# A change to a kernel

A Trainium2 kernel in Tile for eight cores. Each change is traced through the code before it is run; then its result is given, and at the end why.

## The inputs

From the reference program:

~~~python
kernel_name = 'mk_xattn_ffn_d2_seqx_r4_96589d'
~~~

The reference program's inputs, by name, type and shape, before any split over the cores:

~~~text
x: bfloat16 [4, 1024, 256]
ctx_1024: bfloat16 [4, 77, 256]
L0_xattn_Wq: bfloat16 [256, 256]
L0_xattn_bq: bfloat16 [256]
L0_xattn_Wk: bfloat16 [256, 256]
L0_xattn_bk: bfloat16 [256]
L0_xattn_Wv: bfloat16 [256, 256]
L0_xattn_bv: bfloat16 [256]
L0_xattn_Wo: bfloat16 [256, 256]
L0_xattn_bo: bfloat16 [256]
L0_ffn_gate: bfloat16 [256, 8]
L0_ffn_W1: bfloat16 [8, 256, 512]
L0_ffn_b1: bfloat16 [8, 512]
L0_ffn_W2: bfloat16 [8, 512, 256]
L0_ffn_b2: bfloat16 [8, 256]
L1_xattn_Wq: bfloat16 [256, 1024]
L1_xattn_Wk: bfloat16 [256, 1024]
L1_xattn_Wv: bfloat16 [256, 1024]
L1_xattn_Wo: bfloat16 [1024, 256]
L1_xattn_bo: bfloat16 [256]
L1_xattn_q_gamma: bfloat16 [64]
L1_xattn_q_beta: bfloat16 [64]
L1_xattn_k_gamma: bfloat16 [64]
L1_xattn_k_beta: bfloat16 [64]
L1_ffn_gate_w: bfloat16 [8, 256]
L1_ffn_w1: bfloat16 [8, 256, 1024]
L1_ffn_b1: bfloat16 [8, 1024]
L1_ffn_w2: bfloat16 [8, 1024, 256]
L1_ffn_b2: bfloat16 [8, 256]
~~~

## The kernel

This version passes the check below. Parts that the changes do not touch are left out, as marked.

~~~python
import concourse.bass as bass
import concourse.tile as tile
from concourse import mybir, replica_groups
from concourse.libnrt import PhysicalAddress
from contextlib import ExitStack
ACT = mybir.ActivationFunctionType
ALU = mybir.AluOpType
AX = mybir.AxisListType
F32 = mybir.dt.float32
BF = mybir.dt.bfloat16
GROUP = [list(range(8))]
def input_shard_spec():
    return {
        "x": (("core_a", "core_b"), "hbm", None),
        "ctx_1024": (("core_a", "core_b"), None, None),
    }
class Task:
    def __init__(self, gen, prio, after=(), lat=0.0):
        self.gen, self.prio, self.after, self.lat = gen, prio, list(after), lat
        self.ready, self.done = 0.0, None
def run_tasks(tasks):
    now = 0.0
    left = list(tasks)
    while left:
        best, soon = None, None
        for k in left:
            if any(a.done is None for a in k.after):
                continue
            r = max([k.ready] + [a.done + k.lat for a in k.after])
            if r <= now and (best is None or k.prio < best.prio):
                best = k
            if soon is None or r < soon:
                soon = r
        if best is None:
            now = soon
            continue
        try:
            pe, lat = next(best.gen)
            now += pe
            best.ready = now + lat
        except StopIteration:
            best.done = max(now, best.ready)
            left.remove(best)
def kernel(tc, ins, outs):
    nc = tc.nc
    out = outs[0]
    V, S, G, T = nc.vector, nc.scalar, nc.gpsimd, nc.tensor
    P = 128
    SC = 77
    with ExitStack() as es:
        cst = es.enter_context(tc.sbuf_pool(name="cst", bufs=1))
        wk = es.enter_context(tc.sbuf_pool(name="wk", bufs=2))
        xp = es.enter_context(tc.sbuf_pool(name="xp", bufs=4))
        hp = es.enter_context(tc.sbuf_pool(name="hp", bufs=3))
        p1 = es.enter_context(tc.psum_pool(name="p1", bufs=4))
        p2 = es.enter_context(tc.psum_pool(name="p2", bufs=2))
        pid = nc.partition_id()
        def loadw(name, src, shape, eng=nc.sync):
            t = cst.tile(shape, BF, name=name)
            eng.dma_start(out=t[:], in_=src)
            return t
        kd = "(k p) n -> p k n"
        ident = cst.tile([P, P], BF, name="ident")
        G.memset(ident[:], 0.0)
        G.affine_select(out=ident[:], in_=ident[:], compare_op=ALU.not_equal, fill=1.0, base=0,
                        pattern=[[-1, P]], channel_multiplier=1)
        xr = cst.tile([P, 4, 256], BF, name="xr", tag="xr")
        xv = ins["x"][0].rearrange("(h p t) d -> h p t d", h=2, t=2)
        nc.sync.dma_start(out=xr[:, 0:2], in_=xv[0])
        ctx = cst.tile([SC, 256], BF, name="ctx")
        nc.scalar.dma_start(out=ctx[:], in_=ins["ctx_1024"][0])
        nc.sync.dma_start(out=xr[:, 2:4], in_=xv[1])
        wk0 = loadw("wk0", ins["L0_xattn_Wk"].rearrange(kd, p=P), [P, 2, 256])
        wq0 = loadw("wq0", ins["L0_xattn_Wq"].rearrange(kd, p=P), [P, 2, 256])
        wv0 = loadw("wv0", ins["L0_xattn_Wv"].rearrange(kd, p=P), [P, 2, 256])
        rowa = cst.tile([4, P], BF, name="rowa")
        r2 = "(a b) -> a b"
        nc.sync.dma_start(out=rowa[0:2, :], in_=ins["L0_xattn_bq"].rearrange(r2, b=P))
        nc.sync.dma_start(out=rowa[2:4, :], in_=ins["L0_xattn_bk"].rearrange(r2, b=P))
        brow = cst.tile([P, 3, 256], BF, name="brow")
# ... lines 81 to 85 left out
        rows = cst.tile([104, P], BF, name="rows")
# ... lines 87 to 92 left out
        b2p = cst.tile([P, 2, 256], BF, name="b2p")
        V.memset(b2p[:], 0.0)
        g1r = cst.tile([P, 256], BF, name="g1r")
        V.memset(g1r[:], 0.0)
        nc.sync.dma_start(out=g1r[0:8, :], in_=ins["L1_ffn_gate_w"][:, :])
        wv1 = loadw("wv1", ins["L1_xattn_Wv"].rearrange(kd, p=P), [P, 2, 1024])
        wo0 = loadw("wo0", ins["L0_xattn_Wo"].rearrange(kd, p=P), [P, 2, 256])
        g0 = loadw("g0", ins["L0_ffn_gate"].rearrange(kd, p=P), [P, 2, 8])
        nc.sync.dma_start(out=b2p[0:8, 0, :], in_=ins["L0_ffn_b2"][:, :])
        nc.sync.dma_start(out=b2p[0:8, 1, :], in_=ins["L1_ffn_b2"][:, :])
        w10 = cst.tile([P, 8, 2, 512], BF, name="w10", tag="A")
        w20 = cst.tile([P, 8, 4, 256], BF, name="w20", tag="B")
        def load_ffn0(e):
            nc.sync.dma_start(out=w10[:, e:e + 2], in_=ins["L0_ffn_W1"][e:e + 2].rearrange("e (k p) n -> p e k n", p=P))
            nc.sync.dma_start(out=w20[:, e:e + 2], in_=ins["L0_ffn_W2"][e:e + 2].rearrange("e (k p) n -> p e k n", p=P))
        load_ffn0(0)
        w11 = cst.tile([P, 8, 2, 1024], BF, name="w11")
        w21 = cst.tile([P, 8, 8, 256], BF, name="w21")
        nhalf = cst.tile([P, 16], F32, name="nhalf")
        V.memset(nhalf[:], -0.5)
        ones = cst.tile([P, P], BF, name="ones")
        V.memset(ones[:], 1.0)
        mk8 = cst.tile([P, 8], BF, name="mk8")
        V.memset(mk8[:], 1.0)
        G.affine_select(out=mk8[:], in_=mk8[:], compare_op=ALU.is_ge, fill=0.0, base=0,
                        pattern=[[-16, 8]], channel_multiplier=1)
        G.affine_select(out=mk8[:], in_=mk8[:], compare_op=ALU.is_ge, fill=0.0, base=15,
                        pattern=[[16, 8]], channel_multiplier=-1)
        def rstd(var_ap, np_, n, scale=1.0, name="rs"):
            v = wk.tile([P, 16], F32, name=name + "v", tag="rsv", bufs=3)
            r = wk.tile([P, 16], F32, name=name, tag="rs", bufs=3)
            V.tensor_scalar(out=v[0:np_, 0:n], in0=var_ap, scalar1=scale, scalar2=1e-5, op0=ALU.mult, op1=ALU.add)
            G.tensor_tensor(out=r[0:np_, 0:n], in0=v[0:np_, 0:n], in1=nhalf[0:np_, 0:n], op=ALU.pow)
            return r
        def ln_half(xh, xT, name, xn=None):
            mv = wk.tile([P, 2, 2], F32, name="mv", tag="mv")
            for i in range(2):
                st = wk.tile([P, 6], F32, name="st", tag="st")
                V.bn_stats(out=st[:], in_=xh[:, i, :])
                V.bn_aggr(out=mv[:, i, :], in_=st[:])
            rs = rstd(mv[:, :, 1], P, 2)
            if xn is None:
                xn = wk.tile([P, 2, 256], BF, name="xn", tag="xn")
            for i in range(2):
                V.tensor_scalar(out=xn[:, i, :], in0=xh[:, i, :], scalar1=mv[:, i, 0:1],
                                scalar2=rs[:, i:i + 1], op0=ALU.subtract, op1=ALU.mult)
            yield 0.0, 3.0
            pt = p1.tile([P, 2, 256], BF, name="pt", tag="a")
            for k in range(2):
                for i in range(2):
                    T.transpose(pt[:, k, i * P:(i + 1) * P], xn[:, i, k * P:(k + 1) * P], ident[:])
            S.copy(out=xT[:], in_=pt[:])
            yield 0.25, 0.8
        def drain(g):
            for _ in g:
                pass
        blockA = ExitStack()
        stat = cst.tile([P, 2, 10], F32, name="stat")
        V.memset(stat[:], 1.0)
        peer = cst.tile([P, 2, 10], F32, name="peer")
        ccA = blockA.enter_context(tc.collective(replica_groups=GROUP, alternate_barrier_sems=True, shared_outs=[peer[:]], sems=1))
        xT0 = [wk.tile([P, 2, 256], BF, name=f"xT0{h}", tag="xT", bufs=4) for h in range(2)]
        lg = [ln_half(xr[:, 2 * h:2 * h + 2], xT0[h], "a0") for h in range(2)]
        next(lg[0])
        pc = p1.tile([P, 4], BF, name="pc", tag="a")
        T.transpose(pc[:], rowa[:], ident[0:4, 0:4])
        cols0 = cst.tile([P, 4], F32, name="cols0")
        pcx = p1.tile([P, 2, 80], BF, name="pcx", tag="a")
        for k in range(2):
            T.transpose(pcx[:, k, 0:SC], ctx[:, k * P:(k + 1) * P], ident[0:SC, 0:SC])
        cT = cst.tile([P, 2, SC], BF, name="cT")
        S.copy(out=cT[:], in_=pcx[:, :, 0:SC])
        S.copy(out=cols0[:], in_=pc[:])
        S.mul(out=cols0[:, 0:2], in_=cols0[:, 0:2], mul=0.25)
        next(lg[0])
        next(lg[1])
        cTr = cst.tile([P, 2, 17, SC], BF, name="cTr", tag="cTr")
        kbd = cst.tile([P, 2, 8, SC], BF, name="kbd", tag="kbd")
        for j in range(2):
            pk = p1.tile([P, SC], F32, name="pk", tag="a")
            for k in range(2):
                T.matmul(pk[:], lhsT=wk0[:, k, j * P:(j + 1) * P], rhs=cT[:, k, :], start=k == 0, stop=k == 1)
            kT = wk.tile([P, SC], BF, name="kT", tag="kT")
# ... lines 176 to 181 left out
        M = cst.tile([P, 10, 16], F32, name="M")
        G.memset(M[:], 1.0)
        G.affine_select(out=M[:], in_=M[:], compare_op=ALU.is_ge, fill=0.0, base=0,
                        pattern=[[128, 10], [-77, 16]], channel_multiplier=1)
        G.affine_select(out=M[:], in_=M[:], compare_op=ALU.is_ge, fill=0.0, base=76,
                        pattern=[[-128, 10], [77, 16]], channel_multiplier=-1)
        qT = wk.tile([P, 2, 512], BF, name="qT0", tag="tT", bufs=3)
        for j in range(2):
            pq = p1.tile([P, 512], F32, name="pq", tag="a")
# ... lines 191 to 195 left out
        NR = [128, 128, 128, 128, 104]
        E0a = cst.tile([P, 2, 5, 512], BF, name="E0", tag="Z")
        E0 = [E0a[:, j] for j in range(2)]
        for j in range(2):
            for t in range(5):
                n = NR[t]
                c = j * 5 + t
                ps = p1.tile([P, 512], F32, name="ps", tag="a")
# ... lines 204 to 212 left out
        for arm in tc.SwitchCoreId([mybir.EngineType.Pool], n=128):
# ... lines 214 to 218 left out
        with tc.manual_schedule(engines={mybir.EngineType.SP}):
            V.tensor_copy(out=w10[0:1, 2, 0, 0:1], in_=peer[0:1, 0, 0:1])
            load_ffn0(2)
            wq1 = loadw("wq1", ins["L1_xattn_Wq"].rearrange(kd, p=P), [P, 2, 1024])
            load_ffn0(4)
            load_ffn0(6)
            wo1 = loadw("wo1", ins["L1_xattn_Wo"].rearrange(kd, p=P), [P, 8, 256])
            for e in range(8):
                nc.sync.dma_start(out=w11[:, e], in_=ins["L1_ffn_w1"][e].rearrange("(k p) n -> p k n", p=P))
                nc.sync.dma_start(out=w21[:, e], in_=ins["L1_ffn_w2"][e].rearrange("(k p) n -> p k n", p=P))
        vbd = cst.tile([P, 2, 5, P], BF, name="vbd")
        G.memset(vbd[:, :, 4, :], 0.0)
        for t in range(5):
            n = NR[t]
            pv = p1.tile([P, 256], F32, name="pv", tag="a")
# ... lines 234 to 240 left out
        gm = cst.tile([P, 10], F32, name="gm")
        V.tensor_tensor(out=gm[:], in0=stat[:, 0], in1=peer[:, 0], op=ALU.min)
        dd = cst.tile([P, 2, 10], F32, name="dd")
        V.tensor_tensor(out=dd[:, 0], in0=gm[:], in1=stat[:, 0], op=ALU.subtract)
        V.tensor_tensor(out=dd[:, 1], in0=gm[:], in1=peer[:, 0], op=ALU.subtract)
        S.activation(out=dd[:], in_=dd[:], func=ACT.Exp)
        den = cst.tile([P, 2, 10], F32, name="den")
        V.tensor_tensor(out=den[:, 0], in0=dd[:, 0], in1=stat[:, 1], op=ALU.mult)
        V.tensor_tensor(out=den[:, 1], in0=dd[:, 1], in1=peer[:, 1], op=ALU.mult)
        V.tensor_tensor(out=den[:, 0], in0=den[:, 0], in1=den[:, 1], op=ALU.add)
        V.reciprocal(out=den[:, 0], in_=den[:, 0])
        V.tensor_tensor(out=dd[:, 0], in0=dd[:, 0], in1=den[:, 0], op=ALU.mult)
        for j in range(2):
            V.tensor_tensor(out=vbd[:, j], in0=vbd[:, j], in1=dd[:, 0, j * 5:j * 5 + 5, None].broadcast_to((P, 5, P)), op=ALU.mult)
        aT0 = wk.tile([P, 2, 512], BF, name="aT0", tag="tT", bufs=3)
        for j in range(2):
            pa_ = p1.tile([P, 512], F32, name="pa", tag="a")
# ... lines 258 to 264 left out
        x1 = [xp.tile([P, 2, 256], F32, name=f"x1{h}", tag="xs") for h in range(2)]
        for h in range(2):
            po = p1.tile([P, 2, 256], F32, name="po", tag="a")
# ... lines 268 to 273 left out
        kbd1 = cst.tile([P, 8, 2, SC], BF, name="kbd1", tag="kbd")
        G.memset(kbd1[:], 0.0)
        NT1 = [128] * 9 + [80]
        lo = [(i * P) // SC for i in range(10)]
        hi = [min(15, (i * P + 127) // SC) for i in range(10)]
        vbd1 = cst.tile([P, 10, 3, 65], BF, name="vbd1")
        cols = cst.tile([P, 104], F32, name="cols")
        g1 = cst.tile([P, 2, 8], BF, name="g1")
        def ctx_side():
            pc = p1.tile([P, 104], BF, name="pc1", tag="a")
            T.transpose(pc[:], rows[:], ident[0:104, 0:104])
            S.copy(out=cols[:], in_=pc[:])
            S.mul(out=cols[:, 98:100], in_=cols[:, 98:100], mul=0.125)
            pg = p1.tile([P, 2, P], BF, name="pg", tag="a")
            for k in range(2):
                T.transpose(pg[:, k, :], g1r[:, k * P:(k + 1) * P], ident[:])
            V.tensor_copy(out=g1[:], in_=pg[:, :, 0:8])
            yield 0.1, 0.2
            kn = wk.tile([P, 16, 64], BF, name="kn", tag="qn")
            kc = hp.tile([SC, 16, 64], BF, name="kc", tag="h")
            ksq = wk.tile([SC, 16, 64], BF, name="ksq", tag="sq", bufs=1)
            km = cst.tile([SC, 16], F32, name="km")
            pk1 = [p1.tile([SC, 512], F32, name="pk1", tag="a") for _ in range(2)]
            for n in range(2):
                for k in range(2):
                    T.matmul(pk1[n][:], lhsT=cT[:, k, :], rhs=wk1[:, k, n * 512:(n + 1) * 512], start=k == 0, stop=k == 1)
            for n in range(2):
                hv = pk1[n][:].rearrange("p (h d) -> p h d", d=64)
                m_ = km[:, n * 8:n * 8 + 8]
                V.reduce_sum(out=m_, in_=hv, axis=AX.X)
                V.tensor_scalar(out=m_, in0=m_, scalar1=1.0 / 64, scalar2=None, op0=ALU.mult)
                V.tensor_tensor(out=kc[:, n * 8:n * 8 + 8], in0=hv, in1=m_[:, :, None].broadcast_to((SC, 8, 64)), op=ALU.subtract)
            S.activation(out=ksq[:], in_=kc[:], func=ACT.Square)
            ks = cst.tile([SC, 16], F32, name="ks")
            V.reduce_sum(out=ks[:], in_=ksq[:], axis=AX.X)
            krs = rstd(ks[:], SC, 16, scale=1.0 / 64, name="krs")
            V.tensor_tensor(out=kn[0:SC], in0=kc[:], in1=krs[0:SC, :, None].broadcast_to((SC, 16, 64)), op=ALU.mult)
            for i in range(10):
                n, nh = NT1[i], hi[i] - lo[i] + 1
                pv = p1.tile([P, 3, 64], F32, name="pv1", tag="a")
                for k in range(2):
                    T.matmul(pv[0:n, 0:nh, :], lhsT=cTr[:, k].rearrange("p h s -> p (h s)")[:, i * P:i * P + n],
                             rhs=wv1[:, k, lo[i] * 64:(hi[i] + 1) * 64], start=k == 0, stop=k == 1)
                G.tensor_copy(out=vbd1[:, i, 0:nh, 64], in_=M[:, i, lo[i]:hi[i] + 1])
                V.tensor_tensor(out=vbd1[0:n, i, 0:nh, 0:64], in0=pv[0:n, 0:nh, :],
                                in1=M[0:n, i, lo[i]:hi[i] + 1, None].broadcast_to((n, nh, 64)), op=ALU.mult)
                yield 0.2, 0.1
            pkt = p1.tile([P, 8, SC + 1], BF, name="pkt", tag="a")
            for c in range(8):
                T.transpose(pkt[:, c, 0:SC], kn[0:SC].rearrange("p h d -> p (h d)")[:, c * P:(c + 1) * P], ident[0:SC, 0:SC])
            for hh in range(2):
                r = slice(hh * 64, hh * 64 + 64)
                S.activation(out=kbd1[r, :, hh, :], in_=pkt[r, :, 0:SC], func=ACT.Identity,
                             bias=cols[r, 99:100], scale=cols[r, 98:99])
            yield 0.5, 1.0
            for k in range(2):
                wm = wk.tile([P, 16], F32, name="wm", tag="wm")
                wv = wq1[:, k, :].rearrange("p (h d) -> p h d", h=16)
                V.reduce_sum(out=wm[:], in_=wv, axis=AX.X)
                V.tensor_scalar(out=wm[:], in0=wm[:], scalar1=1.0 / 64, scalar2=None, op0=ALU.mult)
                G.tensor_tensor(out=wv, in0=wv, in1=wm[:, :, None].broadcast_to((P, 16, 64)), op=ALU.subtract)
                yield 0.0, 1.5
        gb = [cst.tile([P, 2, P], BF, name=f"gb{h}") for h in range(2)]
        for h in range(2):
            G.memset(gb[h][:], 0.0)
        def softmax_gate(xT, g):
            pl = p1.tile([P, 2, 8], F32, name="pl", tag="a")
            for i in range(2):
                for k in range(2):
                    T.matmul(pl[:, i, :], lhsT=xT[:, k, i * P:(i + 1) * P], rhs=g[:, k, :], start=k == 0, stop=k == 1)
            m8 = wk.tile([P, 2, 8], F32, name="m8", tag="m8")
            for i in range(2):
                V.max(out=m8[:, i, :], in_=pl[:, i, :])
            pr_ = wk.tile([P, 2, 8], F32, name="prb", tag="prb")
            V.tensor_tensor(out=pr_[:], in0=pl[:], in1=m8[:, :, 0:1].broadcast_to((P, 2, 8)), op=ALU.subtract)
            S.activation(out=pr_[:], in_=pr_[:], func=ACT.Exp)
            return pl, m8, pr_
        def gates0(xT, h, Gt):
            pl, m8, pr_ = softmax_gate(xT, g0)
            mk = wk.tile([P, 2, 8], F32, name="mk0", tag="mk0")
            V.tensor_tensor(out=mk[:], in0=pl[:], in1=m8[:, :, 1:2].broadcast_to((P, 2, 8)), op=ALU.is_ge)
            sm = wk.tile([P, 2], F32, name="sm", tag="sm")
# ... lines 356 to 364 left out
        gTs = [cst.tile([P, 2, P], BF, name=f"gT{h}") for h in range(2)]
        def expert_cols(h):
            pgt = p1.tile([P, 2, P], BF, name="pgt", tag="a")
            for i in range(2):
                T.transpose(pgt[:, i, :], gb[h][:, i, :], ident[:])
            S.copy(out=gTs[h][:], in_=pgt[:])
        def prelude0(h):
            yield from ln_half(x1[h], xT1[h], "f")
            gates0(xT1[h], h, G0[h])
            yield 0.2, 2.5
            expert_cols(h)
            yield 0.15, 0.5
            pb = p1.tile([P, 2, 256], F32, name="pb", tag="a")
            for i in range(2):
                T.matmul(pb[:, i, :], lhsT=gTs[h][:, i, :], rhs=b2p[:, 0, :], start=True, stop=True)
            V.tensor_tensor(out=x2[h][:], in0=pb[:], in1=x1[h][:], op=ALU.add)
            yield 0.25, 0.3
        def ffn(xTs, h_, w1, w2, cb, nh, Gt, accs):
            xT, acc = xTs[h_], accs[h_]
            prev = None
            py = None
            for e in range(9):
                ht = hp.tile([P, nh, 256], BF, name="h", tag="h") if e < 8 else None
                for i2 in range(4 if e == 8 else max(4, nh // 2)):
                    if e < 8 and i2 < nh // 2:
                        ph = p2.tile([P, 2, 256], F32, name="ph", tag="up")
                        for u in range(2):
                            i = i2 * 2 + u
                            for k in range(2):
                                T.matmul(ph[:, u, :], lhsT=w1[:, e, k, i * P:(i + 1) * P], rhs=xT[:, k, :], start=k == 0, stop=k == 1)
                        for u in range(2):
                            i = i2 * 2 + u
                            S.activation(out=ht[:, i, :], in_=ph[:, u, :], func=ACT.Relu, bias=cols[:, cb + e * nh + i:cb + e * nh + i + 1])
                        yield 0.46, 0.0
                    if prev is not None:
                        pe_, ph_ = prev
                        i, part = i2 // 2, i2 % 2
                        if i2 == 0:
                            py = p2.tile([P, 2, 256], F32, name="py", tag="dn")
                        for k in range(part * nh // 2, (part + 1) * nh // 2):
                            T.matmul(py[:, i, :], lhsT=ph_[:, k, i * P:(i + 1) * P], rhs=w2[:, pe_, k, :], start=k == 0, stop=k == nh - 1)
                        if part == 1:
                            V.scalar_tensor_tensor(out=acc[:, i, :], in0=py[:, i, :], scalar=Gt[:, i, pe_:pe_ + 1], in1=acc[:, i, :],
                                                   op0=ALU.mult, op1=ALU.add)
                        yield 0.11 * nh / 2, 0.0
                prev = (e, ht)
        HB = [(0, 6), (6, 12), (12, 16)]
        def attn1(h_, i, lat):
            xh, xT2_ = x2[h_], xT2[h_]
            if i == 0:
                yield from ln_half(xh, xT2_, "a1")
            qn = wk.tile([P, 16, 64], BF, name="qn", tag="qn")
            sq = wk.tile([P, 16, 64], BF, name="sq", tag="sq", bufs=1)
            qv = wk.tile([P, 16], F32, name="qv", tag="qv")
            pqs = []
            for n in range(2):
                pq = p1.tile([P, 8, 64], F32, name="pq1", tag="a")
                for k in range(2):
                    T.matmul(pq[:], lhsT=xT2_[:, k, i * P:(i + 1) * P], rhs=wq1[:, k, n * 512:(n + 1) * 512], start=k == 0, stop=k == 1)
                S.activation(out=sq[:, n * 8:n * 8 + 8], in_=pq[:], func=ACT.Square)
                V.reduce_sum(out=qv[:, n * 8:n * 8 + 8], in_=sq[:, n * 8:n * 8 + 8], axis=AX.X)
                pqs.append(pq)
            qrs = rstd(qv[:], P, 16, scale=1.0 / 64, name="qrs")
            for n in range(2):
                V.tensor_tensor(out=qn[:, n * 8:n * 8 + 8], in0=pqs[n][:], in1=qrs[:, n * 8:n * 8 + 8, None].broadcast_to((P, 8, 64)), op=ALU.mult)
            yield 1.0, 6.5 * lat
            pqt = p1.tile([P, 8, P], BF, name="pqt", tag="a")
            for c in range(8):
                T.transpose(pqt[:, c, :], qn[:].rearrange("p h d -> p (h d)")[:, c * P:(c + 1) * P], ident[:])
            qTt = wk.tile([P, 8, P], BF, name="qTt", tag="tT", bufs=3)
            S.activation(out=qTt[:], in_=pqt[:], func=ACT.Identity, bias=cols[:, 97:98], scale=cols[:, 96:97])
            yield 0.5, 1.3 * lat
            E = wk.tile([P, 16, SC], BF, name="E", tag="E")
            mx = wk.tile([P, 16], F32, name="mxh", tag="mxh")
            for (h0, h1) in HB:
                nh = h1 - h0
                psc = p1.tile([P, 6, SC], F32, name="psc", tag="a")
                for c in range(h0 // 2, h1 // 2):
                    T.matmul(psc[:, c * 2 - h0:c * 2 - h0 + 2, :], lhsT=qTt[:, c, :], rhs=kbd1[:, c], start=True, stop=True)
                V.reduce_max(out=mx[:, h0:h1], in_=psc[:, 0:nh, :], axis=AX.X)
                sc = wk.tile([P, 6, SC], F32, name="sc", tag="sc", bufs=3)
                V.tensor_tensor(out=sc[:, 0:nh], in0=psc[:, 0:nh, :], in1=mx[:, h0:h1, None].broadcast_to((P, nh, SC)), op=ALU.subtract)
                S.activation(out=E[:, h0:h1, :], in_=sc[:, 0:nh], func=ACT.Exp)
                yield 0.3, 0.1
            yield 0.0, 2.2 * lat
            ET = wk.tile([P, 10, P], BF, name="ET", tag="ET")
            Ef = E[:].rearrange("p h s -> p (h s)")
            for (a, b) in ((0, 5), (5, 10)):
                pet = p1.tile([P, 5, P], BF, name="pet", tag="a")
# ... lines 454 to 458 left out
                else:
                    S.copy(out=ET[:, a:b - 1, :], in_=pet[:, 0:b - a - 1, :])
                    S.copy(out=ET[0:nlast, b - 1, :], in_=pet[0:nlast, b - a - 1, :])
                yield 0.3, 0.1
            yield 0.0, 1.0 * lat
            an = wk.tile([P, 16, 64], BF, name="an", tag="qn")
            rc = wk.tile([P, 16], F32, name="rc", tag="rc")
# ... lines 466 to 468 left out
            for h in range(16):
                if h == HB[bi][0]:
                    pav = p1.tile([P, 6, 65], F32, name="pav", tag="a")
# ... lines 472 to 484 left out
            pat = p1.tile([P, 8, P], BF, name="pat", tag="a")
            for c in range(8):
                T.transpose(pat[:, c, :], an[:].rearrange("p h d -> p (h d)")[:, c * P:(c + 1) * P], ident[:])
            aT = wk.tile([P, 8, P], BF, name="aT", tag="tT", bufs=3)
            S.copy(out=aT[:], in_=pat[:])
            yield 0.5, 1.3 * lat
            po = p1.tile([P, 256], F32, name="po1", tag="a")
            for k in range(8):
# ... lines 493 to 497 left out
            def __init__(self, make):
                self.make = make
            def __missing__(self, k):
                self[k] = self.make(k)
                return self[k]
        def half_T(n):
            return Lazy(lambda h: wk.tile([P, 2, 256], BF, name=f"{n}{h}", tag="xT", bufs=4))
        def half_x(n):
            return Lazy(lambda h: xp.tile([P, 2, 256], F32, name=f"{n}{h}", tag="xs"))
        xT1, xT2, xT3 = half_T("xT1"), half_T("xT2"), half_T("xT3")
        x2, x3 = half_x("x2"), half_x("x3")
        G0 = [cst.tile([P, 2, 8], F32, name=f"G0{h}") for h in range(2)]
        P0 = [Task(prelude0(h), 1 + 0.1 * h) for h in range(2)]
        C = Task(ctx_side(), 3)
        F0 = [Task(ffn(xT1, h, w10, w20, 0, 4, G0[h], x2), 10 + h, [P0[h]]) for h in range(2)]
        A1 = []
        for h in range(2):
            t0 = Task(attn1(h, 0, 1.2), 2 + 0.1 * h, [F0[h], C] + ([A1[0][0]] if h else []), lat=0.4)
            t1 = Task(attn1(h, 1, 1.2), 2.05 + 0.1 * h, [F0[h], C] + ([A1[0][1]] if h else []), lat=4.5)
            A1.append((t0, t1))
        NB, NO = 11, 3
        F16 = mybir.dt.float16
        I32 = mybir.dt.int32
        ixp = cst.tile([P, NB * P + 512], F16, name="ixp", tag="cTr")
        iota = ixp[:, 0:NB * P]
        posB = ixp[:, NB * P:]
        idf = cst.tile([P, P], F16, name="idf")
        i8 = cst.tile([P, 8], F32, name="i8")
        c8 = cst.tile([P, 2, 8], F32, name="c8")
        pcol = cst.tile([P, NB], F32, name="pcol")
        xn3 = cst.tile([P, 4, 256], BF, name="xn3", tag="xr")
        mk1_ = cst.tile([P, 4, 8], F32, name="mk1_")
        rk = cst.tile([P, 4, 8], F32, name="rk")
        rka = cst.tile([P, 4, 8], F32, name="rka")
        cb = cst.tile([P, 2, 8], BF, name="cb")
        cn = cst.tile([P, 2, 2, 8], F32, name="cn")
        wtok = cst.tile([P, 4], F32, name="wtok")
        late = {}
        def consts1():
            G.iota(iota, pattern=[[1, NB * P]], base=0, channel_multiplier=0, allow_small_or_imprecise_dtypes=True)
            G.iota(i8[:], pattern=[[1, 8]], base=0, channel_multiplier=0, allow_small_or_imprecise_dtypes=True)
            G.iota(c8[:, 0, :], pattern=[[P, 8]], base=0, channel_multiplier=0, allow_small_or_imprecise_dtypes=True)
            G.iota(c8[:, 1, :], pattern=[[-P, 8]], base=896, channel_multiplier=0, allow_small_or_imprecise_dtypes=True)
            G.iota(pcol[:], pattern=[[P, NB]], base=0, channel_multiplier=1, allow_small_or_imprecise_dtypes=True)
            G.tensor_copy(out=idf[:], in_=ident[:])
            for h in range(2):
                G.memset(gb[h][:], 0.0)
            tri = cst.tile([P, P], BF, name="tri")
            G.affine_select(out=tri[:], in_=ones[:], compare_op=ALU.is_ge, fill=0.0, base=-1,
                            pattern=[[1, P]], channel_multiplier=-1)
            late["tri"] = tri
            ltm = cst.tile([P, 15], F32, name="ltm")
            G.memset(ltm[:], 0.0)
            G.memset(ltm[:, 0:7], 1.0)
            lt = cst.tile([P, 8], F32, name="lt")
            G.tensor_copy(out=lt[:], in_=ltm[:, bass.ds(7 - pid, 8)])
            late["lt"] = lt
            cum = cst.tile([P, 4, 16], F32, name="cum")
            G.memset(cum[:], 0.0)
            late["cum"] = cum
            yield 0.0, 0.0
        def open_late():
            cev = cst.tile([P, 8, 8], F32, name="cev")
            a = cst.tile([P, 8, 4, 256], BF, name="allf", tag="B")
            G.memset(a[:], 0.0)
            late["cev"], late["allf"] = cev, a
            late["cc"] = es.enter_context(tc.collective(replica_groups=GROUP, alternate_barrier_sems=True,
                                                        shared_outs=[cev[:], a[:]], sems=5))
            yield 0.0, 0.0
        def prelude1(h):
            yield from ln_half(x3[h], xT3[h], "f", xn3[:, 2 * h:2 * h + 2])
            r = slice(2 * h, 2 * h + 2)
            pl, m8, pr_ = softmax_gate(xT3[h], g1)
            ix = wk.tile([P, 2, 8], mybir.dt.uint32, name="ix", tag="ix")
            for i in range(2):
                V.max_index(out=ix[:, i, :], in_max=m8[:, i, :], in_values=pl[:, i, :])
            ixf = wk.tile([P, 2], F32, name="ixf", tag="ixf")
            V.tensor_copy(out=ixf[:], in_=ix[:, :, 0])
            V.tensor_tensor(out=mk1_[:, r], in0=i8[:, None, :].broadcast_to((P, 2, 8)),
                            in1=ixf[:, :, None].broadcast_to((P, 2, 8)), op=ALU.is_equal)
            late["pr", h] = pr_
            V.tensor_tensor(out=cb[:, h], in0=mk1_[:, 2 * h], in1=mk1_[:, 2 * h + 1], op=ALU.add)
            yield 0.2, 1.0
            pcn = p1.tile([P, 2, 8], F32, name="pcn", tag="a")
            T.matmul(pcn[:, 0], lhsT=late["tri"][:], rhs=cb[:, h], start=True, stop=True)
            T.matmul(pcn[:, 1], lhsT=ones[:], rhs=cb[:, h], start=True, stop=True)
            V.tensor_copy(out=cn[:, h], in_=pcn[:])
            if h == 0:
                V.tensor_copy(out=rk[:, 0], in_=cn[:, 0, 0])
            else:
                V.tensor_tensor(out=rk[:, 2], in0=cn[:, 1, 0], in1=cn[:, 0, 1], op=ALU.add)
            V.tensor_tensor(out=rk[:, 2 * h + 1], in0=rk[:, 2 * h], in1=mk1_[:, 2 * h], op=ALU.add)
            V.tensor_tensor(out=rka[:, r], in0=rk[:, r], in1=c8[:, None, 0, :].broadcast_to((P, 2, 8)), op=ALU.add)
            yield 0.1, 0.5
        def route():
            cum = late["cum"]
            nt = cst.tile([P, 8], F32, name="nt")
            V.tensor_tensor(out=nt[:], in0=cn[:, 0, 1], in1=cn[:, 1, 1], op=ALU.add)
            nb = cst.tile([P, 8], F32, name="nb")
# ... lines 597 to 601 left out
            dv = cst.tile([P, 8], F32, name="dv")
            V.scalar_tensor_tensor(out=dv[:], in0=cum[:, 3, 7:15], scalar=128.0, in1=c8[:, 1, :], op0=ALU.mult, op1=ALU.add)
            ge = cst.tile([P, 4, 8], F32, name="ge")
# ... lines 605 to 608 left out
            pos = cst.tile([P, 4], F32, name="pos")
            V.reduce_sum(out=pos[:], in_=ge[:], axis=AX.X)
            py_ = cst.tile([P, 4 * NB * P + NB * 256], BF, name="py_", tag="A")
            PG = py_[:, 0:4 * NB * P].rearrange("p (t s) -> p t s", t=4)
# ... lines 613 to 616 left out
            eo = cst.tile([P, NO], F32, name="eo")
            tmp = cst.tile([P, NO, 8], F32, name="tmp")
# ... lines 619 to 621 left out
            ei = cst.tile([P, NO], I32, name="ei")
            V.tensor_scalar(out=ei[:], in0=eo[:], scalar1=7.0, scalar2=None, op0=ALU.min)
            late["ei"] = ei
            posh = cst.tile([P, 4], F16, name="posh")
# ... lines 626 to 628 left out
        zz = cst.tile([P, P], BF, name="zz")
        G.memset(zz[:], 0.0)
        bo = cst.tile([P, NO, 8], F32, name="bo")
        stage = {}
        def load_over(j):
            ei = late["ei"]
            ev = nc.values_load(ei[0:1, j:j + 1], engines=[mybir.EngineType.SP, mybir.EngineType.Pool], min_val=0, max_val=7)
            s1 = cst.tile([P, 2, 1024], BF, name=f"s1{j}", tag=["wk1", "wq1", "wk1"][j])
            s2 = cst.tile([P, 8, 256], BF, name=f"s2{j}", tag=["wv1", "wo1", "wv1"][j])
            nc.sync.dma_start(out=s1[:], in_=ins["L1_ffn_w1"][bass.ds(ev, 1)].rearrange("e (k p) n -> p (e k) n", p=P))
            nc.sync.dma_start(out=s2[:], in_=ins["L1_ffn_w2"][bass.ds(ev, 1)].rearrange("e (k p) n -> p (e k) n", p=P))
            G.tensor_copy(out=bo[:, j, :], in_=cols[:, 32:96].rearrange("p (e i) -> p e i", e=8)[:, bass.ds(ev, 1), :].rearrange("p e i -> p (e i)"))
            stage[j] = (s1, s2)
        def sparse_ffn():
            PG, y = late["PG"], late["y"]
            xs = cst.tile([P, 2, NB * P], BF, name="xs", tag="Z")
            n_ = 0
            for (a, b) in ((0, 4), (4, 8), (8, 11)):
                for k in range(2):
                    pg_ = p1.tile([P, 512], F32, name="pgx", tag="a")
# ... lines 649 to 659 left out
            ppos = p1.tile([P, 512], F32, name="ppos", tag="a")
# ... lines 661 to 664 left out
            acc = [p1.tile([P, 2, 256], F32, name=f"acc{u}", tag="a") for u in range(2)]
# ... lines 666 to 671 left out
            def back(blk, last):
                PT = wk.tile([P, 512], BF, name="PT", tag="PT")
                V.tensor_scalar(out=PT[:], in0=posB, scalar1=pcol[:, blk:blk + 1], scalar2=None, op0=ALU.is_equal)
                for t in range(4):
                    T.matmul(acc[t // 2][:, t % 2, :], lhsT=PT[:, t * P:(t + 1) * P], rhs=y[:, blk, :], start=False, stop=last and t % 2 == 1)
            def down(blk, ht):
                w2 = w21[:, blk] if blk < 8 else stage[blk - 8][1]
                py = p2.tile([P, 256], F32, name="pyb", tag="dn")
                for k in range(8):
                    T.matmul(py[:], lhsT=ht[:, k, :], rhs=w2[:, k, :], start=k == 0, stop=k == 7)
                V.tensor_copy(out=y[:, blk, :], in_=py[:])
            prev, prev2 = None, None
            for blk in order:
# ... lines 685 to 687 left out
                ht = hp.tile([P, 8, P], BF, name="hs", tag="h")
                for q in range(2):
                    ph = p2.tile([P, 4, P], F32, name="phs", tag="up")
# ... lines 691 to 713 left out
        def count():
            cc, cev = late["cc"], late["cev"]
            cnt = cst.tile([P, 8], F32, name="cnt")
            V.tensor_tensor(out=cnt[:], in0=cn[:, 0, 1], in1=cn[:, 1, 1], op=ALU.add)
            inc = cc.remote_dma_broadcast_einops(cev[:], cnt[:], remote_sem=cc.sems[0], repeat="R p f -> S p R f")
            cc.wait_inc(cc.sems[0], inc, acquire=[cev[:]], expected_ns=20000)
            yield 0.0, 20.0
            V.tensor_tensor(out=cev[:], in0=cev[:], in1=late["lt"][:, :, None].broadcast_to((P, 8, 8)), op=ALU.mult)
            offs = cst.tile([P, 8], F32, name="offs")
            V.reduce_sum(out=offs[:], in_=cev[:].rearrange("p r e -> p e r"), axis=AX.X)
            kk = cst.tile([P, 4, 8], F32, name="kk")
            V.tensor_tensor(out=kk[:], in0=rk[:], in1=offs[:, None, :].broadcast_to((P, 4, 8)), op=ALU.add)
            V.tensor_scalar(out=kk[:], in0=kk[:], scalar1=640.0, scalar2=None, op0=ALU.is_lt)
            V.tensor_tensor(out=kk[:], in0=kk[:], in1=mk1_[:], op=ALU.mult)
            kp = cst.tile([P, 4], F32, name="kp")
            V.reduce_sum(out=kp[:], in_=kk[:], axis=AX.X)
            V.tensor_tensor(out=wtok[:], in0=wtok[:], in1=kp[:], op=ALU.mult)
            yield 0.0, 0.1
        def side1(h):
            V.reduce_sum(out=wtok[:, 2 * h:2 * h + 2], in_=late["pr", h][:], axis=AX.X)
            V.reciprocal(out=wtok[:, 2 * h:2 * h + 2], in_=wtok[:, 2 * h:2 * h + 2])
            V.tensor_copy(out=gb[h][:, :, 0:8], in_=mk1_[:, 2 * h:2 * h + 2])
            expert_cols(h)
            yield 0.1, 0.1
        def send(t):
            a, cc = late["allf"], late["cc"]
            V.scalar_tensor_tensor(out=a[:, 0, t, :], in0=late["acc"][t // 2][:, t % 2, :], scalar=wtok[:, t:t + 1], in1=x3[t // 2][:, t % 2, :],
                                   op0=ALU.mult, op1=ALU.add)
            for arm in tc.SwitchCoreId([mybir.EngineType.Pool], n=128):
                me = arm.logical % 8
                base = arm.logical - me
                root = me_of[base]
                if me:
                    m = replica_groups.get_dma_mask_from_physical(arm.pa.phys, root.phys)
                    cc.remote_dma(a[:, me, t, :], a[:, 0, t, :], remote_sem=cc.sems[1 + t],
                                  pid=root.pnc, routing_id=root.rid, dma_engine_mask=m)
                else:
                    tot = sum(replica_groups.get_dma_mask_from_physical(me_of[base + r].phys, arm.pa.phys).bit_count() for r in range(1, 8))
                    cc.wait_inc(cc.sems[1 + t], tot, acquire=[a[:, :, t, :]])
            nc.sync.dma_start(out=out[:, :, :].rearrange("b (c h p t) d -> h t p (b c) d", c=2, h=2, t=2)[t // 2][t % 2],
                              in_=a[:, :, t, :])
            yield 0.0, 0.0
        K1 = Task(consts1(), 4, [F0[0], C])
        P1 = [Task(prelude1(h), 1 + 0.1 * h, [*A1[h], K1], lat=0.4) for h in range(2)]
        OL = Task(open_late(), 0, [F0[1]])
        RT = Task(route(), 1.3, [*P1, OL])
        FF = Task(sparse_ffn(), 12, [RT])
        SI = [Task(side1(h), 6, [P1[h]]) for h in range(2)]
        FF.after += SI
        CN = Task(count(), 7, [RT, OL, *SI])
        SD = [Task(send(t), 20 + t, [FF, CN]) for t in range(4)]
        run_tasks([*P0, C, *F0, *A1[0], *A1[1], K1, *P1, OL, RT, CN, FF, *SI, *SD])
~~~

## The check

Each version is built for the chip and then run in the instruction-level simulator with its race detector on. The run must end, and the outputs must be finite and agree with the reference within bounds. A version can fail by a data race, a semaphore race, a deadlock, NaN or inf, wrong values, a read of memory that it has not written, or a refusal by the build. The simulator fills memory that was never written with NaN and refuses most reads of bytes that still belong to an earlier tile. Tile gives a tile its slot at its first write; tiles of one tag take their slots in the order in which the code first writes them, while other ready work may be reordered; a deadlock over slots is found when the kernel is built. The race detector takes semaphore waits and drains, with what follows from them, as order. Queue order serves between TensorE's matmuls and transposes, except in the row-tile case below; on another engine it does not order a compute instruction's write after an earlier compute instruction's read, whatever the distance. It also counts as data races, when nothing orders them, two engines on one PSUM bank and 32-partition quadrant, reads included; two matmuls from different row tiles of one tiling mode into one bank and quadrant; and two Pool instructions in which different Q7 cores both read or both write the same 16 partitions, the cores being counted from each operand's start partition. A wait on an engine's compute instruction covers its earlier compute instructions. Most reads of SBUF or PSUM bytes last written under another tensor's name are refused, padding included.

## Change 1, to the kernel above

~~~diff
--- before.py
+++ after.py
@@ -70,9 +70,13 @@
         ctx = cst.tile([SC, 256], BF, name="ctx")
         nc.scalar.dma_start(out=ctx[:], in_=ins["ctx_1024"][0])
         nc.sync.dma_start(out=xr[:, 2:4], in_=xv[1])
-        wk0 = loadw("wk0", ins["L0_xattn_Wk"].rearrange(kd, p=P), [P, 2, 256])
-        wq0 = loadw("wq0", ins["L0_xattn_Wq"].rearrange(kd, p=P), [P, 2, 256])
-        wv0 = loadw("wv0", ins["L0_xattn_Wv"].rearrange(kd, p=P), [P, 2, 256])
+        w0 = cst.tile([P, 4, 2, 256], BF, name="w0", tag="W0")
+        wk0 = w0[:, 0]
+        nc.sync.dma_start(out=wk0, in_=ins["L0_xattn_Wk"].rearrange(kd, p=P))
+        wq0 = w0[:, 1]
+        nc.sync.dma_start(out=wq0, in_=ins["L0_xattn_Wq"].rearrange(kd, p=P))
+        wv0 = w0[:, 2]
+        nc.sync.dma_start(out=wv0, in_=ins["L0_xattn_Wv"].rearrange(kd, p=P))
         rowa = cst.tile([4, P], BF, name="rowa")
         r2 = "(a b) -> a b"
         nc.sync.dma_start(out=rowa[0:2, :], in_=ins["L0_xattn_bq"].rearrange(r2, b=P))
@@ -96,7 +100,8 @@
         V.memset(g1r[:], 0.0)
         nc.sync.dma_start(out=g1r[0:8, :], in_=ins["L1_ffn_gate_w"][:, :])
         wv1 = loadw("wv1", ins["L1_xattn_Wv"].rearrange(kd, p=P), [P, 2, 1024])
-        wo0 = loadw("wo0", ins["L0_xattn_Wo"].rearrange(kd, p=P), [P, 2, 256])
+        wo0 = w0[:, 3]
+        nc.sync.dma_start(out=wo0, in_=ins["L0_xattn_Wo"].rearrange(kd, p=P))
         g0 = loadw("g0", ins["L0_ffn_gate"].rearrange(kd, p=P), [P, 2, 8])
         nc.sync.dma_start(out=b2p[0:8, 0, :], in_=ins["L0_ffn_b2"][:, :])
         nc.sync.dma_start(out=b2p[0:8, 1, :], in_=ins["L1_ffn_b2"][:, :])
@@ -146,6 +151,13 @@
         def drain(g):
             for _ in g:
                 pass
+        wrm = wk.tile([P, 512], BF, name="wrm", tag="tT", bufs=2)
+        V.memset(wrm[:], 0.0)
+        def warm(n):
+            pw = p2.tile([P, 512], F32, name="pw", tag="up")
+            for _ in range(n):
+                T.matmul(pw[:], lhsT=wrm[:, 0:P], rhs=wrm[:], start=True, stop=True)
+        warm(9)
         blockA = ExitStack()
         stat = cst.tile([P, 2, 10], F32, name="stat")
         V.memset(stat[:], 1.0)
@@ -185,7 +197,7 @@
                         pattern=[[128, 10], [-77, 16]], channel_multiplier=1)
         G.affine_select(out=M[:], in_=M[:], compare_op=ALU.is_ge, fill=0.0, base=76,
                         pattern=[[-128, 10], [77, 16]], channel_multiplier=-1)
-        qT = wk.tile([P, 2, 512], BF, name="qT0", tag="tT", bufs=3)
+        qT = wk.tile([P, 2, 512], BF, name="qT0", tag="tT", bufs=2)
         for j in range(2):
             pq = p1.tile([P, 512], F32, name="pq", tag="a")
             for h in range(2):
@@ -219,14 +231,15 @@
         with tc.manual_schedule(engines={mybir.EngineType.SP}):
             V.tensor_copy(out=w10[0:1, 2, 0, 0:1], in_=peer[0:1, 0, 0:1])
             load_ffn0(2)
-            wq1 = loadw("wq1", ins["L1_xattn_Wq"].rearrange(kd, p=P), [P, 2, 1024])
             load_ffn0(4)
             load_ffn0(6)
+            wq1 = loadw("wq1", ins["L1_xattn_Wq"].rearrange(kd, p=P), [P, 2, 1024])
             wo1 = loadw("wo1", ins["L1_xattn_Wo"].rearrange(kd, p=P), [P, 8, 256])
             for e in range(8):
                 nc.sync.dma_start(out=w11[:, e], in_=ins["L1_ffn_w1"][e].rearrange("(k p) n -> p k n", p=P))
                 nc.sync.dma_start(out=w21[:, e], in_=ins["L1_ffn_w2"][e].rearrange("(k p) n -> p k n", p=P))
-        vbd = cst.tile([P, 2, 5, P], BF, name="vbd")
+        warm(8)
+        vbd = cst.tile([P, 2, 5, P], BF, name="vbd", tag="vbd")
         G.memset(vbd[:, :, 4, :], 0.0)
         for t in range(5):
             n = NR[t]
@@ -252,7 +265,7 @@
         V.tensor_tensor(out=dd[:, 0], in0=dd[:, 0], in1=den[:, 0], op=ALU.mult)
         for j in range(2):
             V.tensor_tensor(out=vbd[:, j], in0=vbd[:, j], in1=dd[:, 0, j * 5:j * 5 + 5, None].broadcast_to((P, 5, P)), op=ALU.mult)
-        aT0 = wk.tile([P, 2, 512], BF, name="aT0", tag="tT", bufs=3)
+        aT0 = wk.tile([P, 2, 512], BF, name="aT0", tag="tT", bufs=2)
         for j in range(2):
             pa_ = p1.tile([P, 512], F32, name="pa", tag="a")
             for t in range(5):
@@ -276,7 +289,14 @@
         NT1 = [128] * 9 + [80]
         lo = [(i * P) // SC for i in range(10)]
         hi = [min(15, (i * P + 127) // SC) for i in range(10)]
-        vbd1 = cst.tile([P, 10, 3, 65], BF, name="vbd1")
+        vbd1 = cst.tile([P, 10, 3, 65], BF, name="vbd1", tag="vbd")
+        bk = cst.tile([P, 16, SC], F32, name="bk", tag="W0")
+        brep = cst.tile([P, P], BF, name="brep")
+        sel2 = cst.tile([P, 2], BF, name="sel2")
+        G.memset(sel2[:], 0.0)
+        G.memset(sel2[0:64, 0:1], 1.0)
+        G.memset(sel2[64:128, 1:2], 1.0)
+        HB = [(0, 6), (6, 12), (12, 16)]
         cols = cst.tile([P, 104], F32, name="cols")
         g1 = cst.tile([P, 2, 8], BF, name="g1")
         def ctx_side():
@@ -289,9 +309,9 @@
                 T.transpose(pg[:, k, :], g1r[:, k * P:(k + 1) * P], ident[:])
             V.tensor_copy(out=g1[:], in_=pg[:, :, 0:8])
             yield 0.1, 0.2
-            kn = wk.tile([P, 16, 64], BF, name="kn", tag="qn")
+            kn = wk.tile([P, 16, 64], BF, name="kn", tag="an")
             kc = hp.tile([SC, 16, 64], BF, name="kc", tag="h")
-            ksq = wk.tile([SC, 16, 64], BF, name="ksq", tag="sq", bufs=1)
+            ksq = hp.tile([SC, 16, 64], BF, name="ksq", tag="h")
             km = cst.tile([SC, 16], F32, name="km")
             pk1 = [p1.tile([SC, 512], F32, name="pk1", tag="a") for _ in range(2)]
             for n in range(2):
@@ -326,6 +346,13 @@
                 S.activation(out=kbd1[r, :, hh, :], in_=pkt[r, :, 0:SC], func=ACT.Identity,
                              bias=cols[r, 99:100], scale=cols[r, 98:99])
             yield 0.5, 1.0
+            V.tensor_copy(out=brep[:], in_=cols[:, 97:98].broadcast_to((P, P)))
+            for (h0, h1) in HB:
+                pb_ = p1.tile([P, 6, SC], F32, name="pbk", tag="a")
+                for c in range(h0 // 2, h1 // 2):
+                    T.matmul(pb_[:, c * 2 - h0:c * 2 - h0 + 2, :], lhsT=brep[:], rhs=kbd1[:, c], start=True, stop=True)
+                S.copy(out=bk[:, h0:h1], in_=pb_[:, 0:h1 - h0, :])
+            yield 0.6, 0.0
             for k in range(2):
                 wm = wk.tile([P, 16], F32, name="wm", tag="wm")
                 wv = wq1[:, k, :].rearrange("p (h d) -> p h d", h=16)
@@ -408,42 +435,47 @@
                                                    op0=ALU.mult, op1=ALU.add)
                         yield 0.11 * nh / 2, 0.0
                 prev = (e, ht)
-        HB = [(0, 6), (6, 12), (12, 16)]
+        qTh, qrs = {}, {}
+        def attn1_q(h):
+            yield from ln_half(x2[h], xT2[h], "a1")
+            qT1 = wk.tile([P, 8, 256], BF, name="qT1", tag="qT1", bufs=1)
+            pss = p1.tile([P, 2, 16], F32, name="pss", tag="a")
+            for c2 in range(4):
+                pq = p1.tile([P, 2, 256], F32, name="pq1", tag="a")
+                for u in range(2):
+                    c = c2 * 2 + u
+                    for k in range(2):
+                        T.matmul(pq[:, u, :], lhsT=wq1[:, k, c * P:(c + 1) * P], rhs=xT2[h][:, k, :], start=k == 0, stop=k == 1)
+                sq = wk.tile([P, 2, 256], BF, name="sq", tag="sq", bufs=3)
+                S.activation(out=sq[:], in_=pq[:], func=ACT.Square)
+                S.activation(out=qT1[:, c2 * 2:c2 * 2 + 2, :], in_=pq[:], func=ACT.Copy, scale=cols[:, 96:97])
+                yield 0.5, 0.0
+                for u in range(2):
+                    c = c2 * 2 + u
+                    for i in range(2):
+                        T.matmul(pss[:, i, c * 2:c * 2 + 2], lhsT=sq[:, u, i * P:(i + 1) * P], rhs=sel2[:], start=True, stop=True)
+                yield 0.2, 0.0
+            v = wk.tile([P, 2, 16], F32, name="qvar", tag="qvar")
+            r = wk.tile([P, 2, 16], F32, name="qrs", tag="qrs")
+            V.tensor_scalar(out=v[:], in0=pss[:], scalar1=1.0 / 64, scalar2=1e-5, op0=ALU.mult, op1=ALU.add)
+            for i in range(2):
+                G.tensor_tensor(out=r[:, i], in0=v[:, i], in1=nhalf[:], op=ALU.pow)
+            qTh[h], qrs[h] = qT1, r
+            yield 0.0, 3.0
         def attn1(h_, i, lat):
-            xh, xT2_ = x2[h_], xT2[h_]
-            if i == 0:
-                yield from ln_half(xh, xT2_, "a1")
-            qn = wk.tile([P, 16, 64], BF, name="qn", tag="qn")
-            sq = wk.tile([P, 16, 64], BF, name="sq", tag="sq", bufs=1)
-            qv = wk.tile([P, 16], F32, name="qv", tag="qv")
-            pqs = []
-            for n in range(2):
-                pq = p1.tile([P, 8, 64], F32, name="pq1", tag="a")
-                for k in range(2):
-                    T.matmul(pq[:], lhsT=xT2_[:, k, i * P:(i + 1) * P], rhs=wq1[:, k, n * 512:(n + 1) * 512], start=k == 0, stop=k == 1)
-                S.activation(out=sq[:, n * 8:n * 8 + 8], in_=pq[:], func=ACT.Square)
-                V.reduce_sum(out=qv[:, n * 8:n * 8 + 8], in_=sq[:, n * 8:n * 8 + 8], axis=AX.X)
-                pqs.append(pq)
-            qrs = rstd(qv[:], P, 16, scale=1.0 / 64, name="qrs")
-            for n in range(2):
-                V.tensor_tensor(out=qn[:, n * 8:n * 8 + 8], in0=pqs[n][:], in1=qrs[:, n * 8:n * 8 + 8, None].broadcast_to((P, 8, 64)), op=ALU.mult)
-            yield 1.0, 6.5 * lat
-            pqt = p1.tile([P, 8, P], BF, name="pqt", tag="a")
-            for c in range(8):
-                T.transpose(pqt[:, c, :], qn[:].rearrange("p h d -> p (h d)")[:, c * P:(c + 1) * P], ident[:])
-            qTt = wk.tile([P, 8, P], BF, name="qTt", tag="tT", bufs=3)
-            S.activation(out=qTt[:], in_=pqt[:], func=ACT.Identity, bias=cols[:, 97:98], scale=cols[:, 96:97])
-            yield 0.5, 1.3 * lat
+            xh, qTt, rs = x2[h_], qTh[h_], qrs[h_]
             E = wk.tile([P, 16, SC], BF, name="E", tag="E")
             mx = wk.tile([P, 16], F32, name="mxh", tag="mxh")
             for (h0, h1) in HB:
                 nh = h1 - h0
                 psc = p1.tile([P, 6, SC], F32, name="psc", tag="a")
                 for c in range(h0 // 2, h1 // 2):
-                    T.matmul(psc[:, c * 2 - h0:c * 2 - h0 + 2, :], lhsT=qTt[:, c, :], rhs=kbd1[:, c], start=True, stop=True)
-                V.reduce_max(out=mx[:, h0:h1], in_=psc[:, 0:nh, :], axis=AX.X)
+                    T.matmul(psc[:, c * 2 - h0:c * 2 - h0 + 2, :], lhsT=qTt[:, c, i * P:(i + 1) * P], rhs=kbd1[:, c], start=True, stop=True)
                 sc = wk.tile([P, 6, SC], F32, name="sc", tag="sc", bufs=3)
-                V.tensor_tensor(out=sc[:, 0:nh], in0=psc[:, 0:nh, :], in1=mx[:, h0:h1, None].broadcast_to((P, nh, SC)), op=ALU.subtract)
+                V.tensor_tensor(out=sc[:, 0:nh], in0=psc[:, 0:nh, :], in1=rs[:, i, h0:h1, None].broadcast_to((P, nh, SC)), op=ALU.mult)
+                G.tensor_tensor(out=sc[:, 0:nh], in0=sc[:, 0:nh], in1=bk[:, h0:h1], op=ALU.add)
+                V.reduce_max(out=mx[:, h0:h1], in_=sc[:, 0:nh], axis=AX.X)
+                V.tensor_tensor(out=sc[:, 0:nh], in0=sc[:, 0:nh], in1=mx[:, h0:h1, None].broadcast_to((P, nh, SC)), op=ALU.subtract)
                 S.activation(out=E[:, h0:h1, :], in_=sc[:, 0:nh], func=ACT.Exp)
                 yield 0.3, 0.1
             yield 0.0, 2.2 * lat
@@ -461,7 +493,7 @@
                     S.copy(out=ET[0:nlast, b - 1, :], in_=pet[0:nlast, b - a - 1, :])
                 yield 0.3, 0.1
             yield 0.0, 1.0 * lat
-            an = wk.tile([P, 16, 64], BF, name="an", tag="qn")
+            an = wk.tile([P, 16, 64], BF, name="an", tag="an")
             rc = wk.tile([P, 16], F32, name="rc", tag="rc")
             pav = None
             b0 = None
@@ -485,7 +517,7 @@
             pat = p1.tile([P, 8, P], BF, name="pat", tag="a")
             for c in range(8):
                 T.transpose(pat[:, c, :], an[:].rearrange("p h d -> p (h d)")[:, c * P:(c + 1) * P], ident[:])
-            aT = wk.tile([P, 8, P], BF, name="aT", tag="tT", bufs=3)
+            aT = wk.tile([P, 8, P], BF, name="aT", tag="tT", bufs=2)
             S.copy(out=aT[:], in_=pat[:])
             yield 0.5, 1.3 * lat
             po = p1.tile([P, 256], F32, name="po1", tag="a")
@@ -508,13 +540,15 @@
         x2, x3 = half_x("x2"), half_x("x3")
         G0 = [cst.tile([P, 2, 8], F32, name=f"G0{h}") for h in range(2)]
         P0 = [Task(prelude0(h), 1 + 0.1 * h) for h in range(2)]
-        C = Task(ctx_side(), 3)
+        C = Task(ctx_side(), 3, P0)
         F0 = [Task(ffn(xT1, h, w10, w20, 0, 4, G0[h], x2), 10 + h, [P0[h]]) for h in range(2)]
-        A1 = []
+        A1, AQ = [], []
         for h in range(2):
-            t0 = Task(attn1(h, 0, 1.2), 2 + 0.1 * h, [F0[h], C] + ([A1[0][0]] if h else []), lat=0.4)
-            t1 = Task(attn1(h, 1, 1.2), 2.05 + 0.1 * h, [F0[h], C] + ([A1[0][1]] if h else []), lat=4.5)
-            A1.append((t0, t1))
+            tq = Task(attn1_q(h), 2 + 0.1 * h, [F0[h], C] + (A1[0] if h else []), lat=0.4)
+            t0 = Task(attn1(h, 0, 1.2), 2.03 + 0.1 * h, [tq])
+            t1 = Task(attn1(h, 1, 1.2), 2.05 + 0.1 * h, [tq], lat=1.5)
+            AQ.append(tq)
+            A1.append([t0, t1])
         NB, NO = 11, 3
         F16 = mybir.dt.float16
         I32 = mybir.dt.int32
@@ -559,7 +593,6 @@
         def open_late():
             cev = cst.tile([P, 8, 8], F32, name="cev")
             a = cst.tile([P, 8, 4, 256], BF, name="allf", tag="B")
-            G.memset(a[:], 0.0)
             late["cev"], late["allf"] = cev, a
             late["cc"] = es.enter_context(tc.collective(replica_groups=GROUP, alternate_barrier_sems=True,
                                                         shared_outs=[cev[:], a[:]], sems=5))
@@ -739,7 +772,7 @@
             a, cc = late["allf"], late["cc"]
             V.scalar_tensor_tensor(out=a[:, 0, t, :], in0=late["acc"][t // 2][:, t % 2, :], scalar=wtok[:, t:t + 1], in1=x3[t // 2][:, t % 2, :],
                                    op0=ALU.mult, op1=ALU.add)
-            for arm in tc.SwitchCoreId([mybir.EngineType.Pool], n=128):
+            for arm in tc.SwitchCoreId([mybir.EngineType.Pool, mybir.EngineType.SP], n=128):
                 me = arm.logical % 8
                 base = arm.logical - me
                 root = me_of[base]
@@ -750,8 +783,8 @@
                 else:
                     tot = sum(replica_groups.get_dma_mask_from_physical(me_of[base + r].phys, arm.pa.phys).bit_count() for r in range(1, 8))
                     cc.wait_inc(cc.sems[1 + t], tot, acquire=[a[:, :, t, :]])
-            nc.sync.dma_start(out=out[:, :, :].rearrange("b (c h p t) d -> h t p (b c) d", c=2, h=2, t=2)[t // 2][t % 2],
-                              in_=a[:, :, t, :])
+                    nc.sync.dma_start(out=out[:, :, :].rearrange("b (c h p t) d -> h t p (b c) d", c=2, h=2, t=2)[t // 2][t % 2],
+                                      in_=a[:, :, t, :])
             yield 0.0, 0.0
         K1 = Task(consts1(), 4, [F0[0], C])
         P1 = [Task(prelude1(h), 1 + 0.1 * h, [*A1[h], K1], lat=0.4) for h in range(2)]
@@ -762,4 +795,4 @@
         FF.after += SI
         CN = Task(count(), 7, [RT, OL, *SI])
         SD = [Task(send(t), 20 + t, [FF, CN]) for t in range(4)]
-        run_tasks([*P0, C, *F0, *A1[0], *A1[1], K1, *P1, OL, RT, CN, FF, *SI, *SD])
+        run_tasks([*P0, C, *F0, *AQ, *A1[0], *A1[1], K1, *P1, OL, RT, CN, FF, *SI, *SD])
~~~

### Trace

1. Diff in order.
 - `w0` [P,4,2,256] BF, tag `W0`: replaces `wk0`, `wq0`, `wv0`, `wo0`.
 - `wrm` (tag `tT`) and `warm(n)` (PSUM tag `up`) are added. `tT` goes from 3 to 2 bufs.
 - The `wq1` load moves after `load_ffn0(6)`; `warm(8)` is added.
 - `vbd` and `vbd1` share tag `vbd`; `bk` takes tag `W0`; `brep`, `sel2` are new; `HB` moves up.
 - `kn` goes to tag `an`, `ksq` to `hp` tag `h`. `bk` is computed from `brep` and `kbd1`.
 - `attn1_q` is new: `qT1` (bufs 1), `pss`, `sq` (bufs 3), `qvar`, `qrs`. `attn1` now scales scores after the matmul.
 - Task edges: C after P0, AQ tasks added.
 - `G.memset(a[:], 0.0)` is removed. The final switch gains SP, and the output DMA moves into the root arm.

2. `w0`. Four DMAs write `w0[:, 0..3]`, each [P,2,256]. The visible read is `wk0[:, k, j * P:(j + 1) * P]`, a slice of an AP, as `E0a[:, j]` already is. Uses of `wq0`, `wv0` and `wo0` lie in lines left out. Every quarter is loaded whole under the name `w0`.

3. Does `bk` overwrite live weights? `w0` is 4·2·256·2 = 4096 B; `bk` is 16·77·4 = 4928 B, so the slot is 4928 B. The first write of `bk` is `S.copy(out=bk[:, h0:h1], ...)` in `ctx_side`, which runs inside `run_tasks`, after the layer-0 attention code. It therefore waits for `w0`'s release, which depends on all its accessors. `HB` covers heads 0–5, 6–11 and 12–15 on all 128 partitions, so every later read of `bk` is of written bytes.

4. Tag `tT`, two slots: `wrm` (1024 B in a 2048 B slot), `qT0`, `aT0`, then four `aT`. `aT0` needs `wrm`'s or `qT0`'s slot, and the last read of `wrm` is `warm(8)`, written before `aT0`. The chain closes. `pw` is [P,512] F32 = 2048 B, one bank; its matmuls are all TensorE in queue order, nobody reads it, and the inputs are zeros from `V.memset(wrm[:], 0.0)`.

5. Tag `vbd`: 2560 B and 3900 B. `vbd1` is first written in `ctx_side`, after the layer-0 `pa` matmuls that read `vbd`. Could bytes of `vbd` be read as `vbd1`? Before the change any unwritten byte of `vbd1` was NaN in a slot of its own, and neither its writes nor its reads change. The set read is therefore still the set written.

6. Tag `h`, three slots, now also `ksq`. Task times by hand: P0[0] finishes at 7.95, F0[0] writes its first piece of `ht0` up to 8.41, then P0[1] finishes and C starts (to 8.51, ready 8.71). F0[0] runs to 8.97, then C's `kc`/`ksq` segment comes. The order is `ht0`, `kc`, `ksq`, `ht1`, so `ksq` finds the third slot free. `ht1` waits for a release. `ht0`'s readers are down matmuls that need only `ht0`, `w20` and `dn`; of `kc`'s readers only the one that writes `ksq` needs an `h` slot. Even with two `ht` live, the oldest one's down matmuls do not depend on `ksq`. No cycle.

7. `wq1` later on SP: the loads before it write `w10` and `w20`, which wait on nothing that C produces. This delays but does not close a loop.

8. `attn1_q`. `pss[:, i, c * 2:c * 2 + 2]` gets 8·2 matmuls of two columns, all with `start=True`. The Trainium skill's PSUM page says that flag clears bits over the bank and not data, and each group is one matmul, so earlier columns survive. `sel2` sums rows 0–63 and 64–127, which are heads 2c and 2c+1. All 32 columns are written before `V.tensor_scalar(out=v[:], in0=pss[:], ...)`. `pss` holds one of the four `a` banks; `pq1` rotates in the rest. `qT1` has one buffer, but tq of h=1 follows `A1[0]`, both readers of h=0.

9. Numbers. Formerly the score was (q·rs·g + b)·k. Now `qT1` = q·g, `psc` = q·g·k, then `sc` = `psc`·rs + `bk`, with `bk` = Σ b·k from `brep`. This is equal algebra, and the maximum is now taken after scaling. Mean removal remains in `wq1`, which C does before tq. `G.tensor_tensor` on `sc` and `bk` has SBUF operands only, which Pool requires. `ACT.Copy` with a [P,1] scale takes the ordinary affine input.

10. `sel2`: `G.memset(sel2[:], 0.0)`, then `G.memset(sel2[64:128, 1:2], 1.0)`. Counted from the start partition, core 4 writes partitions 64–79 in the first and core 0 in the third. Is this pair ordered? The bytes overlap, so this is a WAW pair on one tile. Tile's hook tracks RAW/WAR/WAW for each instruction and emits the semaphores from those dependencies; a required tick not yet observed gives a wait. The dependency is therefore recorded, and the only doubt is whether a same-engine WAW is turned into a wait. This is the most exposed new pair. `sel2[0:64, 0:1]` keeps the same cores.

11. Removed memset of `a`. Who writes it before the root reads `a[:, :, t, :]`? Row 0 by `V.scalar_tensor_tensor`, rows 1–7 by peers' `cc.remote_dma(a[:, me, t, :], ...)`, closed by `cc.wait_inc(..., acquire=[a[:, :, t, :]])`. Non-root cores no longer read those rows, since the output DMA sits in the `else` arm. The memset also made the slot wait for `w20`. `a` stays in `shared_outs`, and `cev` and `peer` have no printed write before their collective either, so opening it claims the buffer. `open_late` follows `F0[1]`.

12. Output on other cores: formerly they stored zeros in seven of the eight slots, which could not match a reference, so the comparison must rest on the root. SP belongs to the switch's engine list, so the DMA is legal in the arm, and it reads `a` after the acquire.

13. Space: `W0` +832, `vbd` −2560, `tT` −2048, `sq` +1024, `qT1` +4096, small ones about +700, net about +2 KiB. The total cannot be formed because tiles lie in left-out lines; the large printed ones leave a few KiB.

14. Weighing: no certain fault was found. The riskiest access is `G.memset(sel2[64:128, 1:2], 1.0)`, closed by the tracked WAW dependency; next come the unzeroed `a`, closed by `acquire=[a[:, :, t, :]]`, and the space. The forecast is a pass, with a Pool data race as the main alternative.

Verdict before the run: it passes the check (chance of passing: 60 in 100).

### Result

The version read memory that it had not written, or went out of bounds.

~~~text
concourse.bass_interp.WorkerFailure: Worker process crashed during simulation: 3 (exit code 1), 4 (exit code 1), 5 (exit code 1), 6 (exit code 1), 7 (exit code 1), 8 (exit code 1)
Worker 3 raised RuntimeError: Attempt to read data for sbuf tensor cols_701 (id: 65) accessed memory that's uninitialized
(The other workers' errors are in this exception's `raised`, and on stderr.)
~~~

## Trying a fix

Worker 3 reports a read of the SBUF tensor `cols_701` where it is uninitialized; the other five workers' texts are not printed. `cols` is filled only by `S.copy(out=cols[:], in_=pc[:])`, in the first segment of `ctx_side`. Its reader in `ffn` is the `Relu` with `bias=cols[:, cb + e * nh + i:...]`. `F0[0]` waits only for `P0[0]`, but `C = Task(ctx_side(), 3, P0)` now also waits for `P0[1]`. While `P0[1]` sits out its latency, `run_tasks` advances `F0[0]`, so the bias read is emitted before the write and no dependency joins them. That task line set it off. A repair must emit the `cols` segment before any task. Running only that segment early keeps the heavy part of C behind P0; dropping `P0` would undo that aim.

~~~diff
--- before.py
+++ after.py
@@ -541,5 +541,7 @@
         G0 = [cst.tile([P, 2, 8], F32, name=f"G0{h}") for h in range(2)]
         P0 = [Task(prelude0(h), 1 + 0.1 * h) for h in range(2)]
-        C = Task(ctx_side(), 3, P0)
+        ctx_gen = ctx_side()
+        next(ctx_gen)
+        C = Task(ctx_gen, 3, P0)
         F0 = [Task(ffn(xT1, h, w10, w20, 0, 4, G0[h], x2), 10 + h, [P0[h]]) for h in range(2)]
         A1, AQ = [], []
~~~

The first `next` emits the transposes, both writes of `cols` and the write of `g1` before `run_tasks`, so every `Relu` bias read follows its write and gets a dependency. No tile or byte is added; two `a` banks are only taken earlier. Faults hidden so far may show: the Pool memset of `sel2` starting at partition 64, the unzeroed `allf`, or the order on tag `h`. These keep the forecast at a moderate pass. Chance of passing: 66 in 100.

The patched version passed the check.

The pass confirms that `cols` was read before its write, and the patch cures that; it was not run on a chip. "A repair must emit the `cols` segment before any task" is too strong: before `F0[0]` is enough. The words "no dependency joins them" hold only for the dependency that the read needed: Tile also tracks a write after a read, so the later write waits for the read. It gives up the wait of this first segment for `P0`, and the modelled clock no longer counts its `yield 0.1, 0.2`. A separate task for it, named as a predecessor of both `F0` tasks and of `C`, would also serve.

## Why change 1 failed

The deciding rule, that an activation's bias read of memory never written fails the check, is from the message; the order is from the code. Tile takes its dependencies from the order in which the code emits accesses, so a write emitted later cannot serve an earlier read. Before the change `C = Task(ctx_side(), 3)` had no predecessor and emitted its first segment at time 0, while the preludes were waiting. A chip would add leftover SBUF bytes as the ReLU bias, so it is harmed (not run).

The trace in hindsight. Step 6 is where the fault was missed. It worked the order out rightly: "`F0[0]` writes its first piece of `ht0` up to 8.41, then P0[1] finishes and C starts". It used this only to count slots of tag `h`, and never asked what that first piece reads. Step 1 lists the edge as "C after P0" and no step tests it against the readers of `cols`.

Two printed lines would have shown it: the `bias=cols[...]` in `ffn` and `S.copy(out=cols[:], ...)` inside `ctx_side`, set beside `F0`, whose predecessors are `[P0[h]]` and not `C`.

The 7.95, 8.41, 8.51 and 8.71 recount correctly, as do the byte differences in step 13. Step 10's doubt about `sel2` was no fault here: the patched version leaves those three memsets alone and passed in the simulator. Step 14 weighs wrongly and its forecast of a pass is false: a certain fault was there to be found, for the emission order is fixed by the code.

To carry over. When a task in a list scheduler gains a predecessor, list every tile it writes and check that each write is still emitted before every read that needs it, through a direct or indirect predecessor or otherwise by an order that the code fixes; a simulated emission order should be checked for first reads as well as for slots.
